# A change to a kernel

A Trainium2 kernel in raw Bass for eight cores. Each change is traced through the code before it is run; then its result is given, and at the end why.

## The inputs

From the reference program:

~~~python
kernel_name = 'mk_flamingo_gated_d2_seqx_r4_b06db5'
~~~

The reference program's inputs, by name, type and shape, before any split over the cores:

~~~text
x: float32 [16, 128, 256]
ctx_1024: float32 [16, 128, 256]
g_xattn: float32 [2]
g_ffn: float32 [2]
L0_xattn_W_Q: float32 [256, 1024]
L0_xattn_W_K: float32 [256, 1024]
L0_xattn_W_V: float32 [256, 1024]
L0_xattn_W_O: float32 [1024, 256]
L0_ffn_gate_w: float32 [32, 256]
L0_ffn_gate_up_w: float32 [32, 256, 256]
L0_ffn_down_w: float32 [32, 256, 128]
L1_xattn_Wq: float32 [256, 256]
L1_xattn_bq: float32 [256]
L1_xattn_Wk: float32 [256, 256]
L1_xattn_bk: float32 [256]
L1_xattn_Wv: float32 [256, 256]
L1_xattn_bv: float32 [256]
L1_ffn_router_w: float32 [4, 256]
L1_ffn_rn_g: float32 [256]
L1_ffn_rn_b: float32 [256]
L1_ffn_w1: float32 [4, 256, 512]
L1_ffn_ln_g: float32 [4, 512]
L1_ffn_ln_b: float32 [4, 512]
L1_ffn_w2: float32 [4, 512, 256]
L1_ffn_on_g: float32 [256]
L1_ffn_on_b: float32 [256]
~~~

## The kernel

This version passes the check below. Parts that the changes do not touch are left out, as marked.

~~~python
import itertools
from contextlib import ExitStack
import concourse.bass as bass
from concourse import mybir
F32 = mybir.dt.float32
F32R = mybir.dt.float32r
ALU = mybir.AluOpType
ACT = mybir.ActivationFunctionType
AX_X = mybir.AxisListType.X
CORES = 8
P = 128
D = 256
KC = D // P
SEQS, SEQ = 16, 128
TILES = SEQS // CORES
TOK = TILES * SEQ
# ... lines 17 to 21 left out
UC = UH // 2
EXPERTS, TOPK, XD = 32, 8, 128
UP = KC * 2 * XD
EW = UP + D
PAIRS = EXPERTS // 2
RAW_SLOTS = 3
SPLIT_SLOTS = 8
WK_PARTS, WQ_PARTS = ((0, 1), (1, 2), (2, 4), (4, 6), (6, 8)), ((0, 2), (2, 4), (4, 6), (6, 8))
WQ_POOL = 2
H_SLOTS = 3
# ... lines 32 to 41 stand in the diff
UNITS_H = [(0, 0), (1, 0), (0, 1), (1, 1)] + [(e, t) for e in range(2, E1) for t in range(TILES)]
UNIT_NO = {unit: i for i, unit in enumerate(UNITS_H)}
NORMS = ([("A", 2)] + [(f"{n}{t}", 1) for n in "BC" for t in range(TILES)] + [("H00", 1), ("H10", 1), ("R", 2)]
         + [(f"H{e}{t}", 1) for e, t in UNITS_H[2:]] + [(f"O{t}", 1) for t in range(TILES)])
NORM_NO = {name: n for n, (name, _) in enumerate(NORMS)}
COLUMNS = [norm for norm in NORMS if norm[0] != "R"] + [("R", 2)]
NORM_AT = {name: sum(k for _, k in COLUMNS[:n]) for n, (name, _) in enumerate(COLUMNS)}
NORM_TILES = sum(k for _, k in NORMS)
NARROW = ("g", "gate", "router", "bq", "bk", "rn_g", "rn_b", "ln_g", "ln_b")
# ... lines 51 to 57 stand in the diff
    with ExitStack() as stack:
        half_lines = itertools.count()
        def sb(name, shape, dt=F32, where=stack):
            return where.enter_context(nc.sbuf_tensor(name, shape, dt))
        def pair(name, shape, where=stack):
            return [sb(f"{name}_hi", shape, F32R, where), sb(f"{name}_lo", shape, F32R, where)]
        def half_line(where=stack):
            where.enter_context(nc.sbuf_tensor(f"half_line{next(half_lines)}", [P, 16], F32))
        def bank(name):
            return stack.enter_context(nc.psum_tensor(name, [P, 512], F32))
        def sems(names):
            return [stack.enter_context(nc.semaphore(n)) for n in names.split()]
        x = sb("x", [P, TILES, D])
        xn = sb("xn", [P, TILES, D])
# ... lines 72 to 74 left out
        xbT = pair("xbT", [P, KC, TOK])
# ... lines 76 to 82 left out
        half_line()
        ckT, cmT = sb("ckT", [P, KC, TOK]), sb("cmT", [P, KC, TOK])
        bq_wide = sb("bq_wide", [P, KC, P])
# ... lines 86 to 94 stand in the diff
        dstats, dmv = sb("dstats", [P, TILES, 6]), sb("dmv", [P, TILES, 2])
        eps_h, cmean = sb("eps_h", [P, TILES]), sb("cmean", [P, TILES])
        ones, warm = sb("ones", [P, P]), sb("warm", [P, 2])
        small = sb("small", [P, sum(SMALL.values())])
        vec, at = {}, 0
        for n, size in SMALL.items():
            vec[n], at = small[:, at:at + size], at + size
        graw = vec["g"]
        gate_raw = vec["gate"].rearrange("p (k e) -> p k e", k=KC)
        router = vec["router"].rearrange("p (k e) -> p k e", k=KC)
        stats, mv = sb("stats", [P, NORM_TILES, 6]), sb("mv", [P, NORM_TILES, 2])
        ve, rstd, shift = (sb(n, [P, NORM_TILES]) for n in ("ve", "rstd", "shift"))
        neghalf = sb("neghalf", [P, TILES])
        neg, sums, rinv = (sb(n, [P, UNITS, UC, 2]) for n in ("neg", "sums", "rinv"))
# ... lines 109 to 115 stand in the diff
        dlog, dex, drest, dtop = (sb(n, [P, TILES, 8]) for n in ("dlog", "dex", "drest", "dtop"))
        dw = sb("dw", [P, TILES, E1])
        with ExitStack() as a:
            w = {n: sb(n, [P, CH, KC, P], F32, a) for n in ("wk", "wq")} | {"wv": sb("wv", [P, KC, HD], F32, a)}
            wo = sb("wo", [P, CH, D], F32, a)
            kT, qT = (sb(n, [P, CH, TOK], F32, a) for n in ("kT", "qT"))
# ... lines 122 to 136 left out
        with ExitStack() as d:
            wd_raw = {n: sb(f"{n}_raw", [P, E1, KC * H1], F32, d) for n in ("w1", "w2")}
            w1 = pair("w1", [P, E1, KC * H1], d)
            z = sb("z", [P, 2, TILES, H1], F32, d)
            a32 = sb("a32", [P, 4, 2, TOK], F32, d)
            oacc, xb, oz, out = (sb(n, [P, TILES, D], F32, d) for n in ("oacc", "xb", "oz", "outs"))
# ... lines 143 to 145 left out
        with ExitStack() as b:
# ... lines 147 to 150 left out
            hx = pair("hx", [P, H_SLOTS, TOK], b)
        with ExitStack() as over_moe:
            sb("under_raw", [P, RAW_SLOTS, 2, EW], F32, over_moe)
            under = SPLIT_SLOTS * EW - KC * HD
            sb("under_hi", [P, under], F32, over_moe)
            wq_hi = sb("wq_hi", [P, CH, KC, P], F32R, over_moe)
            sb("under_lo", [P, under], F32, over_moe)
# ... lines 158 to 164 stand in the diff
            xcT = sb("xcT", [P, KC, TOK], F32, c)
            cp, cpT, bqk = (sb(n, [P, TILES, P], F32, c) for n in ("cp", "cpT", "bqk"))
            stack.push(c.pop_all())
        ring = [bank(f"ring{n}") for n in range(2)]
        sc = [bank(f"sc{n}") for n in range(4)]
        py = [bank(f"py{n}") for n in range(2)]
        x_in, wo_in, ak_in, av_in, aq_in, small_in, rows_in, w1_in, w2_in, out_done = sems(
            "x_in wo_in ak_in av_in aq_in small_in rows_in w1_in w2_in out_done")
        ctx_in, wv_in = sems("ctx_in0 ctx_in1"), sems("wv_in0 wv_in1")
        wk_in, wq_in = (sems(" ".join(f"{n}_in{c}" for c, _ in parts)) for n, parts in (("wk", WK_PARTS), ("wq", WQ_PARTS)))
        moe_in = sems(" ".join(f"moe_in{n}" for n in range(RAW_SLOTS)))
        const_done, tg_done, job_done, warm_done = sems("const_done tg_done job_done warm_done")
        st_done, mv_done, ve_done, rstd_done, shift_done, xn_done = sems("st_done mv_done ve_done rstd_done shift_done xn_done")
        ctx_hi, ctx_lo, xa_turned, xa_hi, wv_high, wv_split, wo_high, wo_split, c_hi, c_lo = sems(
            "ctx_high ctx_split xa_turned xa_hi wv_high wv_split wo_high wo_split c_high c_split")
        o_hi = sems("o_hi0 o_hi1 o_hi2 o_hi3")
        wq_high, wq_split = (sems(" ".join(f"{n}{c}" for c, _ in WQ_PARTS)) for n in ("wq_high", "wq_split"))
        kq_out, xa_out, s_done, neg_done, exp_done, rinv_done, vs_done, pv_done, o_out, o_done, xa_upd = sems(
            "kq_out xa_out s_done neg_done exp_done rinv_done vs_done pv_done o_out o_done xa_upd")
        xb_turned, xb_hi, xb_lo, gate_hi, gate_lo, blog_done, bsilu_done, b_step, share_done = sems(
            "xb_turned xb_hi xb_lo gate_hi gate_lo blog_done bsilu_done b_step share_done")
        whi_done, wlo_done, g_done, u_done, silu_done, h32_done, hhi_done, hlo_done, down_done = sems(
            "whi_done wlo_done g_done u_done silu_done h32_done hhi_done hlo_done down_done")
        y_done = sems("y_done0 y_done1")
        ckm_out, cv_done, cv_out, bq_done, xc_out, cs_done, cneg_done, cexp_done, cinv_done, cm_done, bv_done, cp_out, cu_done, xc_upd = sems(
# ... lines 190 to 211 stand in the diff
            return slice(t * P, t * P + P)
        def attended_bank(u):
            return sc[0] if u == UNITS - 1 else py[0]
        def second_bank(e, t):
            return sc[0][:, 0:D] if (e, t) == (E1 - 1, 1) else py[e % 2][:, t * D:t * D + D]
        def hidden_bank(i):
            return sc[(i + 2) % 4]
        def h_bank(e):
            return sc[2 + e % 2][:, TOK:2 * TOK]
        def down_bank(e, t):
# ... lines 222 to 228 stand in the diff
            for name, parts, sem in (("wk", WK_PARTS, wk_in), ("wq", WQ_PARTS, wq_in)):
                for n, ((c0, c1), landed) in enumerate(zip(parts, sem)):
                    sp.dma_start(w[name][:, c0:c1, :, :], dram[f"{name}{n}"]).then_inc(landed, 16)
# ... lines 232 to 242 left out
            for p in range(PAIRS):
# ... lines 244 to 248 left out
                if p in W1_AFTER:
                    e = W1_AFTER.index(p)
                    sp.dma_start(wd_raw["w1"][:, e, :], dram["w1"][e, :, :]).then_inc(w1_in, 16)
            for e in range(E1):
                sp.dma_start(wd_raw["w2"][:, e, :], dram["w2"][e, :, :]).then_inc(w2_in, 16)
            for t in range(TILES):
                sp.wait_ge(out_ready, t + 1)
# ... lines 256 to 258 left out
        def _(pool):
            pool.memset(ones[:, :], 1.0).then_inc(const_done, 1)
# ... lines 261 to 267 stand in the diff
                pool.wait_ge(ve_done, NORM_NO[name] + 1)
                n, k = NORM_AT[name], dict(NORMS)[name]
                pool.tensor_tensor(rstd[:, n:n + k], ve[:, n:n + k], neghalf[:, 0:k], ALU.pow).then_inc(rstd_done, 1)
            def weights_lo(e):
                pool.wait_ge(whi_done, e + 1)
                s = e % SPLIT_SLOTS
                if e == SPLIT_SLOTS - 3:
                    pool.wait_ge(job_done, done_value("V3"))
                pool.tensor_tensor(moe[1][:, s, :], moe_raw[:, e // 2 % RAW_SLOTS, e % 2, :], moe[0][:, s, :].bitcast(F32),
                                   ALU.subtract).then_inc(wlo_done, 1)
            def dense_lo(e):
                pool.wait_ge(wd_hi, e + 1)
                pool.tensor_tensor(w1[1][:, e, :], wd_raw["w1"][:, e, :], w1[0][:, e, :].bitcast(F32), ALU.subtract).then_inc(wd_lo, 1)
# ... lines 281 to 285 left out
            for half in range(2):
                pool.wait_ge(wv_high, half + 1)
                for k in range(KC):
                    at = (slice(None), k, slice(half * 512, half * 512 + 512))
                    pool.tensor_tensor(wv[1][at], w["wv"][at], wv[0][at].bitcast(F32), ALU.subtract).then_inc(wv_split, 1)
            for c in range(0, CH, 2):
                pool.wait_ge(wo_high, c // UC + 1)
                at = (slice(None), slice(c, c + 2))
                pool.tensor_tensor(wo_parts[1][at], wo[at], wo_parts[0][at].bitcast(F32), ALU.subtract).then_inc(wo_split, 1)
            for n, name in enumerate(("ak", "av")):
                pool.wait_ge(c_hi, n + 1)
                parts = (ak, av)[n]
                pool.tensor_tensor(parts[1][:, :, :], cw[name][:, :, :], parts[0][:, :, :].bitcast(F32), ALU.subtract).then_inc(c_lo, 1)
            for t in range(TILES):
# ... lines 300 to 302 left out
                pool.wait_ge(xn_done, NORM_AT[f"B{t}"] + 1)
            for e in range(2 * TILES, EXPERTS):
# ... lines 305 to 320 stand in the diff
                act.dma_start(ctxT[:, k, :], dram[f"ctxT{k}"]).then_inc(ctx_in[k], 16)
            def weights_hi(e):
# ... lines 323 to 325 left out
                act.activation(moe[0][:, e % SPLIT_SLOTS, :], moe_raw[:, e // 2 % RAW_SLOTS, e % 2, :], ACT.Copy).then_inc(whi_done, 1)
            def exps(u, halves=range(2)):
                b, c0 = unit(u)
                act.wait_ge(neg_done, u + 1)
                for j in halves:
                    for c in range(UC):
                        ins = act.activation(probs[:, b, 2 * (c0 + c) + j, :], sc[2 * (u % 2) + j][:, at_tile(c)], ACT.Exp,
                                             bias=neg[:, u, c, j:j + 1], accum_out=sums[:, u, c, j:j + 1])
# ... lines 334 to 347 left out
            def attended_hi(u):
                b, c0 = unit(u)
                act.wait_ge(pv_done, u + 1)
                act.activation(oT_parts[0][:, c0:c0 + UC, at_tile(b)], attended_bank(u)[:, :].rearrange("p (c n) -> p c n", c=UC),
                               ACT.Copy).then_inc(o_hi[u], 1)
            def c_weights_hi(parts, name, landed):
                act.wait_ge(landed, 16)
                act.activation(parts[0][:, :, :], cw[name][:, :, :], ACT.Copy).then_inc(c_hi, 1)
# ... lines 356 to 360 left out
            act.activation(xaT[0][:, :, :], sc[0][:, :].rearrange("p (k n) -> p k n", k=KC), ACT.Copy).then_inc(xa_hi, 1)
# ... lines 362 to 365 left out
            queries_out(0)
            queries_out(1)
# ... lines 368 to 374 stand in the diff
            c_weights_hi(ak, "ak", ak_in)
            exps(1)
# ... lines 377 to 388 left out
            act.activation(vec["bv"], vec["bv"], ACT.Copy, scale=tg[:, 1:2]).then_inc(bv_done, 1)
# ... lines 390 to 409 left out
            for e in range(EXPERTS):
# ... lines 411 to 413 left out
                act.activation(silu[:, e % 2, :], sc[e % 2][:, 0:TOK], ACT.Silu).then_inc(silu_done, 1)
                if e == 0:
                    weights_hi(SPLIT_SLOTS - 2)
                    act.wait_ge(blog_done, 1)
                    act.activation(below[:, :, :], blog[:, :, :], ACT.Silu).then_inc(bsilu_done, 1)
                    act.activation(above[:, :, :], blog[:, :, :], ACT.Silu, scale=minus_one[:, 0:1]).then_inc(bsilu_done, 1)
                if e == 1:
                    weights_hi(SPLIT_SLOTS - 1)
                if e >= 2 and e + SPLIT_SLOTS - 2 < EXPERTS:
# ... lines 423 to 426 left out
                act.activation(hx[0][:, e % H_SLOTS, :], h_bank(e), ACT.Copy).then_inc(hhi_done, 1)
                if 0 <= e - DENSE_FROM < E1:
# ... lines 429 to 435 stand in the diff
                    act.activation(w2[0][:, n, :], wd_raw["w2"][:, n, :], ACT.Copy).then_inc(w2_hi, 1)
            act.activation(warm[:, 1:2], neghalf[:, 0:1], ACT.Exp).then_inc(warm_done, 1)
            def x_c(t):
                act.wait_ge(job_done, done_value(f"XC{t}"))
                act.activation(xcT[:, :, at_tile(t)], bank_of(f"XC{t}")[:, 0:D].rearrange("p (k n) -> p k n", k=KC),
                               ACT.Copy).then_inc(xc_out, 1)
# ... lines 442 to 445 left out
            def c_turned(t):
                act.wait_ge(job_done, done_value(f"CP{t}"))
                act.activation(cpT[:, t, :], bank_of(f"CP{t}")[:, 0:P], ACT.Copy).then_inc(cp_out, 1)
            def fold(n):
                act.activation(vec[n], vec[n], ACT.Copy, scale=tg[:, 3:4]).then_inc(fold_done, 1)
# ... lines 451 to 462 left out
            def normalise(i):
                e, t = UNITS_H[i]
                at = NORM_AT[f"H{e}{t}"]
# ... lines 466 to 468 left out
                act.activation(z[:, e % 2, t, :], hidden_bank(i)[:, :], ACT.Identity, scale=rstd[:, at:at + 1],
                               bias=shift[:, at:at + 1]).then_inc(z_done, 1)
            def relu(e):
                for h in range(2):
                    name, n = f"Z{e}{h}", 2 * e + h
                    act.wait_ge(job_done, done_value(name))
                    if n >= 4:
                        act.wait_ge(ax_lo, n - 3)
                    for c in range(2):
                        k = e * HC1 + 2 * h + c
                        act.activation(a32[:, n % 4, c, :], bank_of(name)[:, c * TOK:c * TOK + TOK], ACT.Relu,
                                       scale=vec["ln_g"][:, k:k + 1], bias=vec["ln_b"][:, k:k + 1]).then_inc(a32_done, 1)
            for i in range(2 * TILES):
                normalise(i)
            act.wait_ge(dlog_done, 1)
            act.activation(dex[:, :, 0:E1], dlog[:, :, 0:E1], ACT.Exp).then_inc(dex_done, 1)
# ... lines 485 to 487 left out
            normalise(5)
            relu(2)
# ... lines 490 to 495 stand in the diff
                n, k = NORM_AT[name], dict(NORMS)[name]
                for t in range(k):
                    if ready is not None:
                        dve.wait_ge(*ready(t))
                    dve.bn_stats(stats[:, n + t, :], src(t)).then_inc(st_done, 1)
            def reduced(name, eps=EPS_LN):
                n, k = NORM_AT[name], dict(NORMS)[name]
                for t in range(k):
                    dve.wait_ge(st_done, n + t + 1)
                    dve.bn_aggr(mv[:, n + t, :], stats[:, n + t, :]).then_inc(mv_done, 1)
                dve.wait_ge(mv_done, n + k)
                dve.tensor_scalar(ve[:, n:n + k], mv[:, n:n + k, 1], eps, None, ALU.add).then_inc(ve_done, 1)
            def moments(name, src, ready=None):
                measured(name, src, ready)
                reduced(name)
# ... lines 511 to 530 left out
            dve.tensor_tensor(xaT[1][:, :, :], sc[0][:, :].rearrange("p (k n) -> p k n", k=KC), xaT[0][:, :, :].bitcast(F32),
                              ALU.subtract).then_inc(xa_out, 1)
# ... lines 533 to 537 left out
            for half in range(2):
                dve.wait_ge(wv_in[half], 16)
                at = (slice(None), slice(None), slice(half * 512, half * 512 + 512))
                dve.tensor_copy(wv[0][at], w["wv"][at]).then_inc(wv_high, 1)
            def small_weights():
                dve.wait_ge(small_in, 16)
                for n, by in enumerate(("rn_g", "rn_b")):
                    dve.tensor_tensor(rscaled[:, :, n, :], router, vec[by].unsqueeze(2).broadcast_to([P, KC, E1]), ALU.mult
                                      ).then_inc(rscaled_done, 1)
# ... lines 547 to 555 stand in the diff
                at = (slice(None), slice(half * UC, half * UC + UC))
                dve.tensor_copy(wo_parts[0][at], wo[at]).then_inc(wo_high, 1)
            def minus_max(u):
                dve.wait_ge(s_done, u + 1)
                for j in range(2):
                    ins = dve.tensor_reduce(neg[:, u, :, j], sc[2 * (u % 2) + j][:, :].rearrange("p (c n) -> p c n", c=UC), AX_X,
                                            ALU.max, negate=True)
                ins.then_inc(neg_done, 1)
            def scale_values(u):
                b, c0 = unit(u)
                dve.wait_ge(exp_done, u + 1)
                dve.reciprocal(rinv[:, u, :, :], sums[:, u, :, :]).then_inc(rinv_done, 1)
                dve.wait_ge(rinv_done, u + 1)
                dve.wait_ge(job_done, done_value(f"V{u}"))
                at = slice(c0 * P, (c0 + UC) * P)
# ... lines 571 to 573 left out
            def attended_out(u):
                b, c0 = unit(u)
                at = (slice(None), slice(c0, c0 + UC), at_tile(b))
                values = attended_bank(u)[:, :].rearrange("p (c n) -> p c n", c=UC)
                dve.wait_ge(o_hi[u], 1)
                dve.tensor_tensor(oT_parts[1][at], values, oT_parts[0][at].bitcast(F32), ALU.subtract).then_inc(o_out, 1)
            def add_attention(b):
                dve.wait_ge(o_done, b + 1)
                dve.scalar_tensor_tensor(x[:, b, :], py[1][:, b * D:b * D + D], tg[:, 0:1], x[:, b, :],
                                         ALU.mult, ALU.add).then_inc(xa_upd, 1)
# ... lines 584 to 586 left out
            def x_b_lo(t):
                x_lo("XB", py[0][:, t * D:t * D + D].rearrange("p (k n) -> p k n", k=KC), t, xb_hi, xb_lo, xbT)
            minus_max(0)
            small_weights()
            out_weights_hi(0)
            minus_max(1)
            scale_values(0)
# ... lines 594 to 600 stand in the diff
            dve.wait_ge(aq_in, 16)
            for k in range(KC):
                dve.bn_stats(astats[:, k, :], aq[:, k, :]).then_inc(ast_done, 1)
            for k in range(KC):
                dve.wait_ge(ast_done, k + 1)
                dve.bn_aggr(amv[:, k, :], astats[:, k, :]).then_inc(amv_done, 1)
# ... lines 607 to 609 left out
            for k in range(KC):
                dve.tensor_scalar(aq[:, k, :], aq[:, k, :], amv[:, k, 0:1], None, ALU.subtract).then_inc(aq_centred, 1)
# ... lines 612 to 614 left out
            attended_out(2)
            x_b(0)
            attended_out(3)
# ... lines 618 to 625 stand in the diff
                                     vec["bv"].unsqueeze(1).broadcast_to([P, TILES, D]), ALU.mult, ALU.add).then_inc(cv_out, 1)
            dve.wait_ge(cv_out, 1)
            for t in range(TILES):
                dve.bn_stats(vstats[:, t, :], cv[:, t, 0:D]).then_inc(vst_done, 1)
            x_b_lo(1)
            def values_mean():
                for t in range(TILES):
                    dve.wait_ge(vst_done, t + 1)
                    dve.bn_aggr(vmv[:, t, :], vstats[:, t, :]).then_inc(vmv_done, 1)
            def values_centred(t):
                dve.wait_ge(vmv_done, TILES)
                dve.tensor_scalar(cv[:, t, 0:D], cv[:, t, 0:D], vmv[:, t, 0:1], None, ALU.subtract).then_inc(cv_centred, 1)
# ... lines 638 to 640 left out
            def step(ins, sem=b_step):
                steps[0] += 1
                ins.then_inc(sem, 1)
                dve.wait_ge(sem, steps[0])
            def over(a, n):
# ... lines 646 to 654 stand in the diff
                step(dve.scalar_tensor_tensor(bex, below[:, :, :], -1.0, above[:, :, :], ALU.mult, ALU.mult))
                for t in range(TILES):
                    ins = dve.max(btop[:, t, :], bex[:, t, :])
                step(ins)
                for t in range(TILES):
                    ins = dve.match_replace(brest[:, t, :], btop[:, t, :], bex[:, t, :], -1.0)
                step(ins)
# ... lines 662 to 664 left out
            def shares():
                step(dve.scalar_tensor_tensor(chosen, brest[:, :, :], 0.0, bex, ALU.is_lt, ALU.mult))
                dve.scalar_tensor_tensor(share[:, :, :], chosen, tg[:, 2:3], over(binv, EXPERTS), ALU.mult, ALU.mult).then_inc(share_done, 1)
                dve.wait_ge(share_done, 1)
            def add_expert(e, t):
                dve.wait_ge(down_done, TILES * e + (t + 1 if e == EXPERTS - 1 else TILES))
# ... lines 671 to 701 left out
            def centred_c(t):
                dve.tensor_scalar(xn[:, t, :], x[:, t, :], mv[:, NORM_AT[f"C{t}"], 0:1], None, ALU.subtract).then_inc(xc_centred, 1)
# ... lines 704 to 753 left out
            add_expert(EXPERTS - 1, 0)
            measured_c(0)
            reduced("C0")
            add_expert(EXPERTS - 3, 1)
            add_expert(EXPERTS - 2, 1)
            scores_c(0)
            add_expert(EXPERTS - 1, 1)
# ... lines 761 to 769 stand in the diff
            mean_c(0)
            over_sum_c(1)
# ... lines 772 to 784 left out
            hidden_measured(3)
            hidden_shift(2)
# ... lines 787 to 801 stand in the diff
            step(ins, d_step)
            step(dve.memset(dtop[:, :, 2:8], -5.0), d_step)
            for t in range(TILES):
                ins = dve.match_replace(drest[:, t, :], dtop[:, t, :], dex[:, t, :], -1.0)
            step(ins, d_step)
            step(dve.tensor_reduce(dz[:, :], dex[:, :, 0:E1], AX_X, ALU.add), d_step)
            step(dve.tensor_reduce(dtop2[:, :], dtop[:, :, 0:2], AX_X, ALU.add), d_step)
# ... lines 809 to 812 left out
            def add_second(e, tiles=range(TILES)):
                for t in tiles:
                    dve.wait_ge(second_done, 2 * e + (t + 1 if e == E1 - 1 else 2))
# ... lines 816 to 820 left out
                    else:
                        ins = dve.scalar_tensor_tensor(oacc[:, t, :], y, dw[:, t, e:e + 1], oacc[:, t, :], ALU.mult, ALU.add)
                    ins.then_inc(oacc_done, 1)
            def hidden_split(e):
                for n in (2 * e, 2 * e + 1):
                    s = n % 4
                    dve.wait_ge(a32_done, 2 * n + 2)
                    if n >= 4:
                        dve.wait_ge(second_done, n - 3)
                    dve.tensor_copy(ax[0][:, s, :, :], a32[:, s, :, :]).then_inc(ax_hi, 1)
                    dve.wait_ge(ax_hi, n + 1)
                    dve.tensor_tensor(ax[1][:, s, :, :], a32[:, s, :, :], ax[0][:, s, :, :].bitcast(F32), ALU.subtract).then_inc(ax_lo, 1)
# ... lines 833 to 839 left out
            hidden_split(1)
# ... lines 841 to 844 left out
            hidden_reduced(7)
            add_second(0)
# ... lines 847 to 867 stand in the diff
            last_moments(0)
            centred(0)
# ... lines 870 to 874 left out
        def _(pe):
            def turn(name):
                n = job_no[name]
                if n >= 2:
                    pe.wait_ge(*taken[RING_JOBS[n - 2]])
                return bank_of(name)
            def product32(out, stationary, moving, chunks):
                for k in range(chunks):
                    ins = pe.matmul(out, stationary(k), moving(k), start=k == 0, stop=k == chunks - 1)
                return ins
            def product(out, stationary, moving, chunks):
                for k in range(chunks):
# ... lines 887 to 892 stand in the diff
                    pe.matmul(sc[bank][:, 0:P], ones[:, :], ones[:, :], start=True, stop=True)
            def transposed(name, src, t):
                out = turn(name)
                for k in range(KC):
                    ins = pe.transpose(out[:, at_tile(k)], src[:, t, k * P:k * P + P], ident[:, :])
                ins.then_inc(job_done, 1)
            pe.wait_ge(const_done, 1)
# ... lines 900 to 999 left out
            ins.then_inc(job_done, 1)
# ... lines 1001 to 1003 left out
            pe.wait_ge(c_lo, 2)
            pe.wait_ge(exp_done, UNITS)
# ... lines 1006 to 1021 stand in the diff
                if c == 0:
                    pe.wait_ge(aq_centred, KC)
                    pe.wait_ge(ckm_out, KC)
                ins = product32(sc[3][:, c * TOK:c * TOK + TOK], lambda k: aq[:, k, c * P:c * P + P], lambda k: ckT[:, k, :], KC)
# ... lines 1026 to 1031 left out
            def gate_up(e):
                pe.wait_ge(wlo_done, e + 1)
                s = e % SPLIT_SLOTS
                for half, out, sem in ((0, sc[e % 2], g_done), (1, sc[2 + e % 2], u_done)):
# ... lines 1036 to 1043 left out
                    product(out[:, 0:TOK], lambda p, k: moe[p][:, s, (2 * k + half) * XD:(2 * k + half) * XD + XD],
                            lambda q, k: xbT[q][:, k, :], KC).then_inc(sem, 1)
# ... lines 1046 to 1055 left out
            def down(e):
                s = e % SPLIT_SLOTS
                pe.wait_ge(hlo_done, e + 1)
                if e >= 4:
# ... lines 1060 to 1066 stand in the diff
                    if e == EXPERTS - 1 and t:
                        for done in y_done:
                            pe.wait_ge(done, e - 2)
                    product(down_bank(e, t), lambda p, _: hx[p][:, e % H_SLOTS, at_tile(t)],
                            lambda q, _: moe[q][:, s, UP:EW], 1).then_inc(down_done, 1)
            for e in range(EXPERTS):
# ... lines 1073 to 1078 left out
            pe.wait_ge(silu_done, EXPERTS - 1)
            for t in range(TILES):
                product32(sc[0][:, (t + 1) * P:(t + 2) * P], lambda k: bq_wide[:, k, :], lambda k: ckT[:, k, at_tile(t)], KC).then_inc(bq_keys, 1)
# ... lines 1082 to 1085 left out
            def c_scores(t):
                pe.wait_ge(ckm_out, KC + 1)
                pe.wait_ge(xc_out, t + 1)
                product32(sc[t][:, 0:P], lambda k: xcT[:, k, at_tile(t)], lambda k: cmT[:, k, at_tile(t)], KC).then_inc(cs_done, 1)
            def c_turned(t):
                out = turn(f"CP{t}")
                pe.wait_ge(cexp_done, t + 1)
                pe.transpose(out[:, 0:P], cp[:, t, :], ident[:, :]).then_inc(job_done, 1)
            def c_values(t):
                pe.wait_ge(cp_out, t + 1)
                pe.wait_ge(cv_centred, TILES + 1)
                pe.matmul(py[t][:, 0:D + 1], cpT[:, t, :], cv[:, t, 0:D + 1], start=True, stop=True).then_inc(cu_done, 1)
            def x_d(t):
                pe.wait_ge(xc_upd, t + 1)
                transposed(f"XD{t}", xn, t)
            keep_warm(1)
# ... lines 1102 to 1108 stand in the diff
            c_scores(1)
            x_d(0)
            keep_warm(1)
            c_turned(1)
            def hidden_part(i, k):
                e, t = UNITS_H[i]
# ... lines 1115 to 1120 stand in the diff
                    ins = pe.matmul(hidden_bank(i)[:, :], xdT[p][:, k, at_tile(t)], w1[q][:, e, k * H1:k * H1 + H1],
                                    start=k == 0 and n == 0, stop=k == KC - 1 and n == 2)
                if k == KC - 1:
                    ins.then_inc(hid_done, 1)
# ... lines 1125 to 1127 left out
            def turned(e):
                for h in range(2):
                    out = turn(f"Z{e}{h}")
                    for t in range(TILES):
                        pe.wait_ge(z_done, UNIT_NO[e, t] + 1)
                        for c in range(2):
                            at = (2 * h + c) * P
                            ins = pe.transpose(out[:, c * TOK + t * P:c * TOK + t * P + P], z[:, e % 2, t, at:at + P], ident[:, :])
                    ins.then_inc(job_done, 1)
            def second(e):
                if e >= 2:
                    pe.wait_ge(oacc_done, TILES * (e - 1))
                if e == 1:
                    pe.wait_ge(dlogits_done, TILES)
                for c in range(HC1):
                    n = 2 * e + c // 2
                    if c % 2 == 0:
                        pe.wait_ge(ax_lo, n + 1)
                    if c == 0:
                        pe.wait_ge(w2_lo, e + 1)
                    for t in range(TILES):
                        for k, (p, q) in enumerate(PASSES):
                            ins = pe.matmul(second_bank(e, t), ax[p][:, n % 4, c % 2, at_tile(t)], w2[q][:, e, c * D:c * D + D],
                                            start=c == 0 and t == 0 and k == 0, stop=c == HC1 - 1 and k == len(PASSES) - 1,
                                            skip_group_check=True)
                    if c % 2:
                        ins.then_inc(second_done, 1)
# ... lines 1155 to 1166 stand in the diff
            hidden_part(0, 1)
            x_d(1)
            for i in range(1, 2 * TILES):
                hidden(i)
# ... lines 1171 to 1177 stand in the diff
            hidden(5)
            turned(1)
# ... lines 1180 to 1225 left out
    for core in range(CORES):
# ... lines 1227 to 1236 left out
~~~

## The check

Each version is built for the chip and then run in the instruction-level simulator with its race detector on. The run must end, and the outputs must be finite and agree with the reference within bounds. A version can fail by a data race, a semaphore race, a deadlock, NaN or inf, wrong values, a read of memory that it has not written, or a refusal by the build. The simulator fills memory that was never written with NaN and refuses most reads of bytes that still belong to an earlier tile. The race detector takes semaphore waits and drains, with what follows from them, as order. Queue order serves between TensorE's matmuls and transposes, except in the row-tile case below; on another engine it does not order a compute instruction's write after an earlier compute instruction's read, whatever the distance. It also counts as data races, when nothing orders them, two engines on one PSUM bank and 32-partition quadrant, reads included; two matmuls from different row tiles of one tiling mode into one bank and quadrant; and two Pool instructions in which different Q7 cores both read or both write the same 16 partitions, the cores being counted from each operand's start partition. A wait on an engine's compute instruction covers its earlier compute instructions. Most reads of SBUF or PSUM bytes last written under another tensor's name are refused, padding included.

## Change 1, to the kernel above

~~~diff
--- before.py
+++ after.py
@@ -32,10 +32,10 @@
 XA_AT = CH - 4
 DENSE_FROM = 22
 SECOND_FROM = 27
+THIRD_AFTER = ("H00", "H01", "H11")
 W1_AFTER = (6, 8, 10, 12)
 E1, H1 = 4, 512
 HC1 = H1 // P
-E2S = E1 - 1
 EPS_LN = 1e-5
 EPS_GATE = 1e-8
 PASSES = ((0, 0), (0, 1), (1, 0))
@@ -51,7 +51,7 @@
 SMALL = {"g": 4, "gate": KC * EXPERTS, "router": KC * E1, "bq": KC, "bk": KC, "rn_g": KC, "rn_b": KC,
          "ln_g": E1 * HC1, "ln_b": E1 * HC1, "bv": D, "on_g": D, "on_b": D}
 RING_JOBS = ([f"K{i}" for i in range(CH // 2)] + [f"Q{i}" for i in range(CH // 2)] + [f"V{n}" for n in range(4)]
-             + ["CK", "RS", "LG"]
+             + ["CK", "LG"]
              + ["XC0", "CP0", "XC1", "XD0", "CP1", "XD1"]
              + [f"Z{e}{h}" for e in range(E1) for h in range(2)])
 def program(nc, dram):
@@ -86,9 +86,11 @@
         cv = sb("cv", [P, TILES, D + 16])
         ident = sb("ident", [P, P])
         tg = sb("tg", [P, 4])
-        gate = pair("gate", [P, KC, EXPERTS])
+        gate = sb("gate", [P, KC, 2, EXPERTS], F32R)
         rscaled, rsums = sb("rscaled", [P, KC, 2, E1]), sb("rsums", [P, E1])
-        rg = pair("rg", [P, KC, E1])
+        rg = sb("rg", [P, KC, 2, E1], F32R)
+        blogits, rlogits = sb("blogits", [P, TILES, EXPERTS]), sb("rlogits", [P, TILES, E1])
+        sb("spare_line", [P, 24])
         dlogits = sb("dlogits", [P, TILES, E1])
         astats, amv = sb("astats", [P, KC, 6]), sb("amv", [P, KC, 2])
         vstats, vmv = sb("vstats", [P, TILES, 6]), sb("vmv", [P, TILES, 2])
@@ -109,7 +111,7 @@
         bneg, btotal, binv = (sb(n, [P, TILES]) for n in ("bneg", "btotal", "binv"))
         blog, brest, share = (sb(n, [P, TILES, EXPERTS]) for n in ("blog", "brest", "share"))
         below, above = (sb(n, [P, TILES, EXPERTS]) for n in ("below", "above"))
-        minus_one = sb("minus_one", [P, 1])
+        minus_one, eps_ln, root = sb("minus_one", [P, 1]), sb("eps_ln", [P, 1]), sb("root", [P, TILES])
         btop = sb("btop", [P, TILES, TOPK])
         cneg, csums, cinv = (sb(n, [P, TILES]) for n in ("cneg", "csums", "cinv"))
         dneg, dz, dtop2, dden, dinv = (sb(n, [P, TILES]) for n in ("dneg", "dz", "dtop2", "dden", "dinv"))
@@ -158,7 +160,7 @@
             wv_hi = sb("wv_hi", [P, KC, HD], F32R, over_moe)
         wq, wv = [wq_hi, wq_lo], [wv_hi, wv_lo]
         with ExitStack() as c:
-            w2 = pair("w2", [P, E2S, HC1 * D], c)
+            w2 = pair("w2", [P, E1, HC1 * D], c)
             half_line(c)
             xdT = pair("xdT", [P, KC, TOK], c)
             ax = pair("ax", [P, 4, 2, TOK], c)
@@ -190,22 +192,22 @@
             "ckm_out cv_done cv_out bq_done xc_out cs_done cneg_done cexp_done cinv_done cm_done bv_done cp_out cu_done xc_upd")
         ast_done, amv_done, aq_centred, vst_done, vmv_done, cv_centred, xc_centred, cscaled_done, cmean_done, bq_keys, bqk_out, dst_done, dmv_done, eps_done = sems(
             "ast_done amv_done aq_centred vst_done vmv_done cv_centred xc_centred cscaled_done cmean_done bq_keys bqk_out dst_done dmv_done eps_done")
-        wd_hi, wd_lo, xd_hi, xd_lo, rscaled_done, rg_hi, rg_lo, rsum_done, logits_done, dlogits_done, dlog_done, dex_done, d_step = sems(
-            "wd_hi wd_lo xd_hi xd_lo rscaled_done rg_hi rg_lo rsum_done logits_done dlogits_done dlog_done dex_done d_step")
-        w2_hi, w2_lo, ax_hi, ax_lo, hid_done, z_done, a32_done, second_done, oacc_done, fold_done, oz_done, xb_done, out_ready = sems(
-            "w2_high w2_split ax_high ax_split hid_done z_done a32_done second_done oacc_done fold_done oz_done xb_done out_ready")
+        wd_hi, wd_lo, xd_hi, xd_lo, rscaled_done, rg_hi, rg_lo, rsums_done, rsum_done, logits_done, rlogits_done, dlogits_done, dlog_done, dex_done, d_step = sems(
+            "wd_hi wd_lo xd_hi xd_lo rscaled_done rg_hi rg_lo rsums_done rsum_done logits_done rlogits_done dlogits_done dlog_done dex_done d_step")
+        w2_hi, w2_lo, ax_hi, ax_lo, hid_done, z_done, a32_done, second_done, oacc_done, fold_done, oz_done, xb_done, root_done, rroot_done, out_ready = sems(
+            "w2_high w2_split ax_high ax_split hid_done z_done a32_done second_done oacc_done fold_done oz_done xb_done root_done rroot_done out_ready")
         job_no = {name: n for n, name in enumerate(RING_JOBS)}
-        routed = ring[job_no["LG"] % 2]
-        bex, chosen = (routed[:, n * TILES * EXPERTS:(n + 1) * TILES * EXPERTS].rearrange("p (t e) -> p t e", e=EXPERTS) for n in (1, 2))
+        routed = ring[(job_no["LG"] + 1) % 2]
+        bex, chosen = (routed[:, n * TILES * EXPERTS:(n + 1) * TILES * EXPERTS].rearrange("p (t e) -> p t e", e=EXPERTS) for n in (2, 3))
         taken = {f"K{i}": (kq_out, i + 1) for i in range(CH // 2)} | {f"Q{i}": (kq_out, CH // 2 + i + 1) for i in range(CH // 2)}
         taken |= {f"V{n}": (vs_done, n + 1) for n in range(4)}
-        taken |= {"CK": (ckm_out, KC), "RS": (rsum_done, 1), "LG": (blog_done, 1)}
+        taken |= {"CK": (ckm_out, KC), "LG": (blog_done, 1)}
         for t in range(TILES):
             taken |= {f"XC{t}": (xc_out, t + 1), f"CP{t}": (cp_out, t + 1),
                       f"XD{t}": (xd_lo, t + 1)}
         taken |= {f"Z{e}{h}": (a32_done, 4 * e + 2 * h + 2) for e in range(E1) for h in range(2)}
         def bank_of(name):
-            return ring[job_no[name] % 2]
+            return ring[(job_no[name] + 1) % 2]
         def done_value(name):
             return job_no[name] + 1
         def at_tile(t):
@@ -222,7 +224,7 @@
             return (*py, *ring)[(e + t * (e == EXPERTS - 1)) % 4][:, t * D:t * D + D]
         def unit(u):
             return u * UH // HEADS, u * UC % CH
-        CONSTS = 5
+        CONSTS = 6
         block = stack.enter_context(nc.Block())
         @block.sync
         def _(sp):
@@ -261,7 +263,8 @@
             pool.memset(ident[:, :], 0.0).then_inc(const_done, 1)
             pool.memset(neghalf[:, :], -0.5).then_inc(const_done, 1)
             pool.memset(minus_one[:, :], -1.0).then_inc(const_done, 1)
-            pool.wait_ge(const_done, 4)
+            pool.memset(eps_ln[:, :], EPS_LN).then_inc(const_done, 1)
+            pool.wait_ge(const_done, 5)
             pool.affine_select(out=ident[:, :], in_=ident[:, :], compare_op=ALU.not_equal, fill=1.0, base=0,
                                pattern=[[-1, P]], channel_multiplier=1).then_inc(const_done, 1)
             def rsqrt(name):
@@ -305,16 +308,22 @@
                 weights_lo(e)
             for e in range(E1):
                 dense_lo(e)
-            def second_lo(e):
+            def second_lo(e, quarter=None):
                 pool.wait_ge(w2_hi, e + 1)
-                pool.tensor_tensor(w2[1][:, e, :], wd_raw["w2"][:, e, :], w2[0][:, e, :].bitcast(F32), ALU.subtract).then_inc(w2_lo, 1)
+                n = HC1 * D // 4
+                at = slice(None) if quarter is None else slice(quarter * n, quarter * n + n)
+                pool.tensor_tensor(w2[1][:, e, at], wd_raw["w2"][:, e, at], w2[0][:, e, at].bitcast(F32), ALU.subtract).then_inc(w2_lo, 1)
             pool.wait_ge(down_done, TILES * (EXPERTS - SPLIT_SLOTS + 3))
             second_lo(0)
-            for name, _ in NORMS[NORM_NO["C0"]:]:
+            for name, _ in NORMS[NORM_NO["C0"]:NORM_NO["O0"]]:
                 rsqrt(name)
                 if name == "C1":
+                    pool.wait_ge(xc_centred, TILES)
                     second_lo(1)
                     second_lo(2)
+                    second_lo(3, 0)
+                if name in THIRD_AFTER:
+                    second_lo(3, THIRD_AFTER.index(name) + 1)
         @block.scalar
         def _(act):
             for k in range(KC):
@@ -368,7 +377,7 @@
             act.wait_ge(small_in, 16)
             act.activation(tg[:, :], graw, ACT.Tanh).then_inc(tg_done, 1)
             act.wait_ge(tg_done, 1)
-            act.activation(gate[0][:, :, :], gate_raw, ACT.Copy).then_inc(gate_hi, 1)
+            act.activation(gate[:, :, 0, :], gate_raw, ACT.Copy).then_inc(gate_hi, 1)
             queries_out(2)
             queries_out(3)
             exps(0)
@@ -429,7 +438,7 @@
                     n = e - DENSE_FROM
                     act.wait_ge(w1_in, 16 * E1)
                     act.activation(w1[0][:, n, :], wd_raw["w1"][:, n, :], ACT.Copy).then_inc(wd_hi, 1)
-                if 0 <= e - SECOND_FROM < E2S:
+                if 0 <= e - SECOND_FROM < E1:
                     n = e - SECOND_FROM
                     act.wait_ge(w2_in, 16 * E1)
                     act.wait_ge(wlo_done, EXPERTS)
@@ -490,6 +499,13 @@
             normalise(6)
             normalise(7)
             relu(3)
+            def last_root(t):
+                n = NORM_AT[f"O{t}"]
+                act.wait_ge(mv_done, n + 1)
+                act.activation(root[:, t:t + 1], mv[:, n, 1:2], ACT.Sqrt, bias=eps_ln[:, 0:1]).then_inc(root_done, 1)
+            act.activation(warm[:, 1:2], ones[:, 0:1], ACT.Sqrt).then_inc(warm_done, 1)
+            for t in range(TILES):
+                last_root(t)
         @block.vector
         def _(dve):
             def measured(name, src, ready=None):
@@ -547,9 +563,9 @@
                 dve.tensor_scalar(bq_wide[:, :, :], vec["bq"].unsqueeze(2).broadcast_to([P, KC, P]), D ** -0.5, None, ALU.mult
                                   ).then_inc(bq_done, 1)
                 dve.wait_ge(rscaled_done, 2)
-                dve.tensor_copy(rg[0][:, :, :], rscaled[:, :, 0, :]).then_inc(rg_hi, 1)
+                dve.tensor_copy(rg[:, :, 0, :], rscaled[:, :, 0, :]).then_inc(rg_hi, 1)
                 dve.wait_ge(rg_hi, 1)
-                dve.tensor_tensor(rg[1][:, :, :], rscaled[:, :, 0, :], rg[0][:, :, :].bitcast(F32), ALU.subtract).then_inc(rg_lo, 1)
+                dve.tensor_tensor(rg[:, :, 1, :], rscaled[:, :, 0, :], rg[:, :, 0, :].bitcast(F32), ALU.subtract).then_inc(rg_lo, 1)
             def out_weights_hi(half):
                 dve.wait_ge(wo_in, 16)
                 dve.wait_ge(job_done, done_value(f"K{CH // 2 - 1}"))
@@ -594,7 +610,7 @@
             out_weights_hi(1)
             minus_max(2)
             dve.wait_ge(gate_hi, 1)
-            dve.tensor_tensor(gate[1][:, :, :], gate_raw, gate[0][:, :, :].bitcast(F32), ALU.subtract).then_inc(gate_lo, 1)
+            dve.tensor_tensor(gate[:, :, 1, :], gate_raw, gate[:, :, 0, :].bitcast(F32), ALU.subtract).then_inc(gate_lo, 1)
             scale_values(1)
             attended_out(0)
             minus_max(3)
@@ -618,8 +634,6 @@
             x_b_lo(0)
             add_attention(1)
             x_b(1)
-            dve.wait_ge(job_done, done_value("RS"))
-            dve.tensor_copy(rsums[:, :], bank_of("RS")[:, 0:E1]).then_inc(rsum_done, 1)
             dve.wait_ge(cv_done, 1)
             dve.wait_ge(bv_done, 1)
             dve.scalar_tensor_tensor(cv[:, :, 0:D], sc[1][:, :].rearrange("p (t n) -> p t n", t=TILES), tg[:, 1:2],
@@ -646,9 +660,10 @@
                 return a[:, :].unsqueeze(2).broadcast_to([P, TILES, n])
             def routing():
                 dve.wait_ge(job_done, done_value("LG"))
-                logits = bank_of("LG")[:, 0:TILES * EXPERTS].rearrange("p (t e) -> p t e", e=EXPERTS)
-                step(dve.tensor_reduce(bneg[:, :], logits, AX_X, ALU.max, negate=True))
-                dve.scalar_tensor_tensor(blog[:, :, :], logits, -1.0, over(bneg, EXPERTS), ALU.add, ALU.add).then_inc(blog_done, 1)
+                halves_of = bank_of("LG")[:, 0:2 * TILES * EXPERTS].rearrange("p (t h e) -> p t e h", h=2, e=EXPERTS)
+                step(dve.tensor_reduce(blogits[:, :, :], halves_of, AX_X, ALU.add))
+                step(dve.tensor_reduce(bneg[:, :], blogits[:, :, :], AX_X, ALU.max, negate=True))
+                dve.scalar_tensor_tensor(blog[:, :, :], blogits[:, :, :], -1.0, over(bneg, EXPERTS), ALU.add, ALU.add).then_inc(blog_done, 1)
             def largest():
                 dve.wait_ge(bsilu_done, 2)
                 step(dve.reciprocal(above[:, :, :], above[:, :, :]))
@@ -761,9 +776,11 @@
             measured_c(1)
             reduced("C1")
             centred_c(0)
+            centred_c(1)
             over_sum_c(0)
+            dve.wait_ge(rsums_done, 1)
+            dve.tensor_copy(rsums[:, :], sc[2][:, TOK:TOK + E1]).then_inc(rsum_done, 1)
             add_c(0)
-            centred_c(1)
             scores_c(1)
             x_d_lo(0)
             moments_d(0)
@@ -787,15 +804,22 @@
             hidden_reduced(3)
             dve.wait_ge(rstd_done, NORM_NO["R"] + 1)
             dve.wait_ge(logits_done, 1)
+            dve.tensor_reduce(rlogits[:, :, :], py[1][:, 0:2 * TILES * E1].rearrange("p (t h e) -> p t e h", h=2, e=E1), AX_X, ALU.add
+                              ).then_inc(rlogits_done, 1)
+            dve.wait_ge(rlogits_done, 1)
             dve.wait_ge(rsum_done, 1)
             for t in range(TILES):
-                dve.scalar_tensor_tensor(dlogits[:, t, :], py[1][:, t * E1:t * E1 + E1], rstd[:, r + t:r + t + 1],
+                dve.scalar_tensor_tensor(dlogits[:, t, :], rlogits[:, t, :], rstd[:, r + t:r + t + 1],
                                          rsums[:, :], ALU.mult, ALU.add).then_inc(dlogits_done, 1)
             hidden_shift(3)
             dve.wait_ge(dlogits_done, TILES)
             steps[0] = 1
             step(dve.tensor_reduce(dneg[:, :], dlogits[:, :, :], AX_X, ALU.max, negate=True), d_step)
             dve.tensor_tensor(dlog[:, :, 0:E1], dlogits[:, :, :], over(dneg, E1), ALU.add).then_inc(dlog_done, 1)
+            dve.wait_ge(fold_done, 2)
+            dve.wait_ge(cmean_done, TILES)
+            for t in range(TILES):
+                dve.scalar_tensor_tensor(xb[:, t, :], xn[:, t, :], cmean[:, t:t + 1], vec["on_b"], ALU.add, ALU.add).then_inc(xb_done, 1)
             dve.wait_ge(dex_done, 1)
             for t in range(TILES):
                 ins = dve.max(dtop[:, t, :], dex[:, t, :])
@@ -847,21 +871,24 @@
             hidden_shift(7)
             hidden_split(2)
             add_second(1)
-            dve.wait_ge(fold_done, 2)
-            dve.wait_ge(cmean_done, TILES)
-            for t in range(TILES):
-                dve.scalar_tensor_tensor(xb[:, t, :], xn[:, t, :], cmean[:, t:t + 1], vec["on_b"], ALU.add, ALU.add).then_inc(xb_done, 1)
+            hidden_split(3)
             add_second(2)
             def last_moments(t):
                 add_second(E1 - 1, (t,))
-                moments(f"O{t}", lambda _: oacc[:, t, :], lambda _: (oacc_done, TILES * (E1 - 1) + t + 1))
+                measured(f"O{t}", lambda _: oacc[:, t, :], lambda _: (oacc_done, TILES * (E1 - 1) + t + 1))
+                n = NORM_AT[f"O{t}"]
+                dve.wait_ge(st_done, n + 1)
+                dve.bn_aggr(mv[:, n, :], stats[:, n, :]).then_inc(mv_done, 1)
+                dve.wait_ge(mv_done, n + 1)
             def centred(t):
                 n = NORM_AT[f"O{t}"]
                 dve.scalar_tensor_tensor(oz[:, t, :], oacc[:, t, :], mv[:, n, 0:1], vec["on_g"],
                                          ALU.subtract, ALU.mult).then_inc(oz_done, 1)
             def finished(t):
                 n = NORM_AT[f"O{t}"]
-                dve.wait_ge(rstd_done, NORM_NO[f"O{t}"] + 1)
+                dve.wait_ge(root_done, t + 1)
+                dve.reciprocal(rstd[:, n:n + 1], root[:, t:t + 1]).then_inc(rroot_done, 1)
+                dve.wait_ge(rroot_done, t + 1)
                 dve.wait_ge(oz_done, t + 1)
                 dve.wait_ge(xb_done, t + 1)
                 dve.scalar_tensor_tensor(out[:, t, :], oz[:, t, :], rstd[:, n:n + 1], xb[:, t, :], ALU.mult, ALU.add).then_inc(out_ready, 1)
@@ -887,6 +914,11 @@
                     for n, (p, q) in enumerate(PASSES):
                         ins = pe.matmul(out, stationary(p, k), moving(q, k), start=k == 0 and n == 0,
                                         stop=k == chunks - 1 and n == 2)
+                return ins
+            def both_halves(out, stationary, moving, n):
+                for k in range(KC):
+                    pe.matmul(out, stationary(0, k), moving[:, k, :, :], start=k == 0, stop=False, skip_group_check=True)
+                    ins = pe.matmul(out[:, 0:n], stationary(1, k), moving[:, k, 0, :], start=False, stop=k == KC - 1, skip_group_check=True)
                 return ins
             def keep_warm(n, bank=3):
                 for _ in range(n):
@@ -1006,16 +1038,12 @@
             for t in range(TILES):
                 ins = product(sc[1][:, t * D:t * D + D], lambda p, k: ctx[p][:, k, at_tile(t)], lambda q, k: av[q][:, k, :], KC)
             ins.then_inc(cv_done, 1)
-            out = turn("RS")
-            pe.wait_ge(rscaled_done, 2)
-            product32(out[:, 0:E1], lambda k: ones[:, :], lambda k: rscaled[:, k, 1, :], KC).then_inc(job_done, 1)
             def router_logits(t):
                 if t == 0:
                     turn("LG")
                     pe.wait_ge(gate_lo, 1)
                 pe.wait_ge(xb_lo, t + 1)
-                ins = product(bank_of("LG")[:, t * EXPERTS:t * EXPERTS + EXPERTS], lambda p, k: xbT[p][:, k, at_tile(t)],
-                              lambda q, k: gate[q][:, k, :], KC)
+                ins = both_halves(bank_of("LG")[:, 2 * t * EXPERTS:2 * (t + 1) * EXPERTS], lambda p, k: xbT[p][:, k, at_tile(t)], gate, EXPERTS)
                 if t == TILES - 1:
                     ins.then_inc(job_done, 1)
             def query_keys(c):
@@ -1060,7 +1088,7 @@
                     for done in y_done:
                         pe.wait_ge(done, e - 3)
                 elif e >= 2:
-                    pe.wait_ge(*taken["RS"])
+                    pe.wait_ge(*taken["CK"])
                     pe.wait_ge(*taken["LG"])
                     pe.wait_ge(share_done, 1)
                 for t in range(TILES):
@@ -1102,7 +1130,9 @@
             x_c(0)
             keep_warm(2)
             c_scores(0)
-            keep_warm(3)
+            pe.wait_ge(rscaled_done, 2)
+            product32(sc[2][:, TOK:TOK + E1], lambda k: ones[:, :], lambda k: rscaled[:, k, 1, :], KC).then_inc(rsums_done, 1)
+            keep_warm(4)
             c_turned(0)
             x_c(1)
             c_values(0)
@@ -1115,6 +1145,8 @@
                 if k == 0:
                     pe.wait_ge(xd_lo, t + 1)
                     pe.wait_ge(wd_lo, e + 1)
+                    if i == 0:
+                        pe.wait_ge(rsum_done, 1)
                     if i >= 4:
                         pe.wait_ge(z_done, i - 3)
                 for n, (p, q) in enumerate(PASSES):
@@ -1155,12 +1187,14 @@
             def second_last():
                 e = E1 - 1
                 pe.wait_ge(oacc_done, TILES * (e - 1))
+                pe.wait_ge(w2_lo, E1 + 3)
                 for t in range(TILES):
                     for c in range(HC1):
                         n = 2 * e + c // 2
-                        pe.wait_ge(a32_done, 2 * n + c % 2 + 1)
-                        ins = pe.matmul(second_bank(e, t), a32[:, n % 4, c % 2, at_tile(t)], wd_raw["w2"][:, e, c * D:c * D + D],
-                                        start=c == 0, stop=c == HC1 - 1)
+                        pe.wait_ge(ax_lo, n + 1)
+                        for k, (p, q) in enumerate(PASSES):
+                            ins = pe.matmul(second_bank(e, t), ax[p][:, n % 4, c % 2, at_tile(t)], w2[q][:, e, c * D:c * D + D],
+                                            start=c == 0 and k == 0, stop=c == HC1 - 1 and k == len(PASSES) - 1)
                     ins.then_inc(second_done, 1)
             hidden_part(0, 0)
             c_values(1)
@@ -1171,7 +1205,7 @@
             pe.wait_ge(rg_lo, 1)
             pe.wait_ge(cmean_done, TILES)
             for t in range(TILES):
-                ins = product(py[1][:, t * E1:t * E1 + E1], lambda p, k: xdT[p][:, k, at_tile(t)], lambda q, k: rg[q][:, k, :], KC)
+                ins = both_halves(py[1][:, 2 * t * E1:2 * (t + 1) * E1], lambda p, k: xdT[p][:, k, at_tile(t)], rg, E1)
             ins.then_inc(logits_done, 1)
             turned(0)
             hidden(4)
~~~

### Trace

1. Hunks in order.
- Constants: `THIRD_AFTER` in, `E2S` out.
- `RING_JOBS` loses RS; `bank_of` and `routed` use index+1; `bex`/`chosen` move to blocks 2 and 3.
- `gate` and `rg` become single tensors with a hi/lo axis; `blogits`, `rlogits`, `spare_line`, `eps_ln`, `root` are new.
- `w2` grows from 3 to 4 slots.
- New semaphores; `CONSTS` 6.
- Pool: `second_lo` in quarters, a wait on `xc_centred`, no rsqrt for O0/O1.
- ACT: `gate` hi, a fourth w2 hi, `last_root`.
- DVE: `rg`/`gate` lo, RS copy removed and re-placed, routing reduces, `centred_c(1)` earlier, `rlogits`, `xb` earlier, `hidden_split(3)`, reciprocal in `finished`.
- PE: `both_halves`, RS product into sc[2], down wait on CK, `hidden_part` wait on `rsum_done`, three-pass `second_last`.

2. Ring banks. The K, Q and V jobs are 0..11, CK is 12, LG 13, XC0 14. LG: (13+1)%2 = 0, and it was 14%2 = 0. XC0 stays in ring[1], and so on through Z31. CK moves to ring[1]. `turn("LG")` waits on job 11, V3 (`vs_done` 4), the previous tenant of ring[0]; `turn("XC0")` waits on CK, the previous ring job of ring[1]. `down(2)` writes ring[0] and `down(3)` ring[1]; both wait on `taken["CK"]`, `taken["LG"]` and `share_done`, which covers CK's new bank and the DVE operands `bex` and `chosen`.

3. LG layout. Logits take 2·2·32 = 128 columns, 0..127; `bex` is 128..191, `chosen` 192..255. No overlap.

4. `both_halves`. At k=0 the hi stationary writes 64 columns with start; lo·hi then adds to columns 0..31. At k=1 both add. Bits were set by the first matmul, so all accumulate. The t=1 start clears bits of the whole bank, but t=0 is complete by then, and the Trainium skill's PSUM page states that clearing touches bits, not data. The sum over h gives hi·hi + lo·hi + hi·lo, the same three passes as `PASSES`. Is the moving operand `moving[:, k, :, :]` legal with a two-dimensional `out`? Both have 64 (or 8) contiguous elements and step one row in dim 0; whether the builder compares shapes rather than counts is not printed, a residual risk.

5. Routing. `halves_of` is "p t e h" reduced over h into `blogits`; `step` waits before the max, and again before `blog`. `steps[0]` counts the extra increment itself. `blog_done` follows the PSUM read through that step. The in-bank DVE writes come after LG has finished.

6. RS in sc[2]. Does the product at columns 256..259 meet a reader of expert 30? `down(30)` waits `hlo_done` 31, after the ACT and DVE reads of `h_bank(30)`, and precedes this product on PE. The DVE copy waits `rsums_done` 1. The next PE write to sc[2] is `hidden_part(0, 0)`, hidden_bank(0) = sc[2], which now waits `rsum_done` 1. `keep_warm(4)` writes sc[3] and `c_scores` sc[0], sc[1]. The DVE copy precedes `add_c(0)`, and the PE product precedes `c_turned(0)`, so no cycle arises.

7. Removed RS wait on DVE: the next operations keep `cv_done` and `bv_done`. `rsums` is first read at `dlogits`, after `rsum_done`.

8. `centred_c(1)` needs C1's mean, which `reduced("C1")` waited for. `add_c(0)` concerns tile 0. The body of `add_c` is left out. The Pool wait for `xc_centred` 2 follows `reduced("C1")` and needs nothing later from Pool on the printed lines.

9. w2 overlay. EW = 768. From the base: moe_raw 0..18432, moe hi to 43008, moe lo to 67584 (3072 per slot). Now w2 hi is 0..16384, lo 16384..32768. The hi writes, n=3 included, stay in moe_raw and wait `wlo_done` 32. `second_lo(0)` covers 16384..20480: the end of moe_raw and hi slot 0, expert 24, while `down_done` 54 means experts through 26 are finished. `second_lo(2)` reaches slot 3, expert 27, but follows ve_done of C1, which follows `add_expert(31, 1)`. These close.

10. Later members of that stack: xdT 32832..36928, ax to 53312, xcT to 55360, cp to 56384, cpT to 57408, bqk to 58432. bqk is the early one: it lies in moe lo slot 4 and the first 64 bytes of slot 5. `bq_keys` is issued after the expert loop, and TensorE matmuls complete in program order, so at most a final down or two could remain; those read slots 6 and 7 from 61440. The loop's tail is left out, but slots 4 and 5 seem clear under any such lag. The end lies below moe lo's end, so the overlay does not raise the peak; the added top-level tensors total about 400 bytes.

11. `w2_lo` counts: 1, 2, 3, then quarters after C1, H00, H01, H11 give 4..7; `E1 + 3` = 7. The NORMS order is H00, H10, R, H01, H11, so `index + 1` yields 1, 2, 3. `w2_hi` reaches 4 at expert 30.

12. `hidden_split(3)`: n=6 needs `a32_done` 14 and `second_done` 3; n=7 needs 16 and 4. `relu(3)` needs `ax_lo` 3 and 4, from `hidden_split(1)`. Could DVE block PE? `second(2)` needs `oacc_done` 2 and `ax_lo` up to 6, `second_last` needs 4; `add_second(1)` and `hidden_split(2)` come first on DVE. PE's tail order is left out, but neither of those waits needs `add_second(2)`.

13. `second_last`: (3,0) uses py[1], freed by `oacc_done` 4; (3,1) uses sc[0], last read by `normalise(6)`, which precedes z, a32 and `ax_lo` 7. Increments 7 and 8 match `add_second`.

14. `xb` earlier: xn's final value is behind `logits_done`, which needs both xdT tiles, hence XD1. `fold_done` 2 comes from ACT; the fold calls are left out, and ACT's next printed dependency on this DVE stretch, `dlog_done`, is already raised.

15. Final root: `mv_done` n+1 gates ACT, `root_done` gates the reciprocal, `rroot_done` gates its use. `eps_ln` is set before Pool's wait for 5, long before any rstd that ACT's inputs depend on. sqrt(var + eps) then reciprocal equals the former power; the Trainium skill's ScalarE page warns that sqrt has a loose budget, with measured error of 58 ULP, small here. Constants count: four memsets, eps_ln fifth, affine sixth.

16. `rlogits`: columns 0..15 of py[1]; `second(1)` waits `dlogits_done`, after the reduce.

17. Weighing: no fault follows from the printed lines. The riskiest new access is the RS product in sc[2], closed by `pe.wait_ge(rsum_done, 1)`; the remaining doubt is the moving shape and the unseen tails. The forecast is a pass.

Verdict before the run: it passes the check (chance of passing: 79 in 100).

### Result

The version passed the check.

## Why change 1 passed

A near version failed with a data race:

~~~text
PsumBankConflict: PSUM bank conflict (core 0): DVE READ(sc3) and the earlier PE WRITE(sc3) both use PSUM bank 5, partitions 0-31, and nothing orders them: the earlier instruction is PE instruction #846 and engine DVE is only synchronized with PE instructions through #842.
Prior Instruction I-2637 :  PE Matmult out=[dt.float32@sc3_set:[[512, 128], [1, 128]]] in=[dt.float32@ones_set:[[128, 128], [1, 128]], dt.float32@ones_set:[[128, 128], [1, 128]]] start_tensor_calc=True stop_tensor_calc=True tile_size=(128, 128) tile_position=(0, 0) 
[cut]
~~~

From that version to this one:

~~~diff
--- before.py
+++ after.py
@@ -780,5 +780,5 @@
             over_sum_c(0)
             dve.wait_ge(rsums_done, 1)
-            dve.tensor_copy(rsums[:, :], sc[3][:, TOK:TOK + E1]).then_inc(rsum_done, 1)
+            dve.tensor_copy(rsums[:, :], sc[2][:, TOK:TOK + E1]).then_inc(rsum_done, 1)
             add_c(0)
             scores_c(1)
@@ -1132,5 +1132,5 @@
             c_scores(0)
             pe.wait_ge(rscaled_done, 2)
-            product32(sc[3][:, TOK:TOK + E1], lambda k: ones[:, :], lambda k: rscaled[:, k, 1, :], KC).then_inc(rsums_done, 1)
+            product32(sc[2][:, TOK:TOK + E1], lambda k: ones[:, :], lambda k: rscaled[:, k, 1, :], KC).then_inc(rsums_done, 1)
             keep_warm(4)
             c_turned(0)
@@ -1146,5 +1146,5 @@
                     pe.wait_ge(xd_lo, t + 1)
                     pe.wait_ge(wd_lo, e + 1)
-                    if i == 1:
+                    if i == 0:
                         pe.wait_ge(rsum_done, 1)
                     if i >= 4:
~~~

The easiest place to break was the router-sum product, moved out of the ring into an `sc` bank that PE writes again soon after. `rsums_done` rises on the product's last matmul, and DVE then copies `sc[2][:, TOK:TOK + E1]`. That wait covers PE only up to the product, so it does not order any later PE write to the copy's bank against the copy.

In the passing version the following `keep_warm(4)` uses the default `bank=3`, which is sc[3]. `c_scores` uses sc[0] and sc[1]. PE next writes sc[2] in `hidden_part(0, 0)`, since `hidden_bank(0)` is `sc[(0 + 2) % 4]`, and there `if i == 0: pe.wait_ge(rsum_done, 1)` holds it until the copy is done.

The near version put product and copy in sc[3]. The message names a PE matmul of `ones` by `ones` into sc3, the `keep_warm` form, as instruction #846. DVE was synchronised only through #842, likely the product's last matmul, with #846 the fourth warm-up after it. Its `if i == 1` guard protected sc[3] only at `hidden_bank(1)`, after the warm-ups. The deciding rule, two engines on one bank and quadrant with nothing ordering them, is in the message and on the PSUM page, which calls it a hardware error.

The trace in hindsight. Step 6 decided it: it placed the product, the warm-up writes and the next sc[2] write in their banks and found the `rsum_done` wait. The result settles the doubt left in steps 4 and 17, whether the builder takes a three-dimensional moving slice against a two-dimensional `out`, and the doubts over the unseen tails in the simulator. Steps 8, 10, 12 and 14 rested partly on left-out lines: the body of `add_c`, the end of the expert loop, PE's tail order and the fold calls.

To carry over. When a PE product read by another engine moves to a different PSUM bank, list every later PE write to that bank, warm-up matmuls included, and check that each one that the reader's own wait does not cover comes behind a PE wait for the reader; a wait on the product covers none of them.
